# A change to a kernel

A Trainium2 kernel in Tile for eight cores. Each change is traced through the code before it is run; then its result is given, and at the end why.

## The inputs

From the reference program:

~~~python
kernel_name = 'mk_prb_d1_jaxref_r4_d07222'
~~~

The reference program's inputs, by name, type and shape, before any split over the cores:

~~~text
L0_attn_h_t: bfloat16 [8, 1024, 256]
L0_attn_W_DQ: bfloat16 [256, 32]
L0_attn_b_DQ: bfloat16 [32]
L0_attn_W_UQ: bfloat16 [32, 1024]
L0_attn_b_UQ: bfloat16 [1024]
L0_attn_W_DKV: bfloat16 [256, 32]
L0_attn_b_DKV: bfloat16 [32]
L0_attn_W_UK: bfloat16 [32, 1024]
L0_attn_b_UK: bfloat16 [1024]
L0_attn_W_UV: bfloat16 [32, 1024]
L0_attn_b_UV: bfloat16 [1024]
L0_attn_W_QR: bfloat16 [32, 256]
L0_attn_b_QR: bfloat16 [256]
L0_attn_W_KR: bfloat16 [256, 32]
L0_attn_b_KR: bfloat16 [32]
L0_attn_W_O: bfloat16 [1024, 256]
L0_attn_b_O: bfloat16 [256]
L0_ffn_g_info: bfloat16 [12, 2, 256]
L0_ffn_W_qkv: bfloat16 [256, 768]
L0_ffn_W_proj: bfloat16 [256, 256]
L0_ffn_b_proj: bfloat16 [256]
~~~

## The kernel

This version passes the check below. Parts that the changes do not touch are left out, as marked.

~~~python
import math
import concourse.bass as bass
import concourse.tile as tile
from concourse import mybir
from concourse.masks import make_identity
F32 = mybir.dt.float32
F16 = mybir.dt.float16
BF16 = mybir.dt.bfloat16
I32 = mybir.dt.int32
AF = mybir.ActivationFunctionType
ALU = mybir.AluOpType
AX = mybir.AxisListType
NT = 8
NH = 8
# ... lines 15 to 21 stand in the diff
    return {"L0_attn_h_t": (("core_a", "core_b", "hbm"), None, None)}
def kernel(tc, ins, outs):
    nc = tc.nc
# ... lines 25 to 28 left out
    with contextlib.ExitStack() as st:
        cp = st.enter_context(tc.sbuf_pool(name="const", bufs=1))
        wp = st.enter_context(tc.sbuf_pool(name="work", bufs=2))
        ep = st.enter_context(tc.sbuf_pool(name="ep", bufs=1))
# ... lines 33 to 39 stand in the diff
            return ps_a.tile(shape, dt, tag="acc", name="acc")
        x_sb = cp.tile([128, NT, 256], BF16, name="x_sb")
        xv = I("h_t")[0].rearrange("(p n) d -> p n d", n=NT)
# ... lines 43 to 46 left out
        wqkv = cp.tile([128, 2, 768], BF16, name="wqkv")
# ... lines 48 to 60 left out
        wuq = cp.tile([33, 1024], BF16, name="wuq")
        nc.sync.dma_start(out=wuq[0:32, :], in_=I("W_UQ")[:, :])
        nc.sync.dma_start(out=wuq[32:33, :], in_=I("b_UQ").rearrange("(o d) -> o d", o=1))
        wuk = cp.tile([32, 1024], BF16, name="wuk")
        nc.sync.dma_start(out=wuk[:], in_=I("W_UK")[:, :])
        wuv = cp.tile([33, 1024], BF16, name="wuv")
# ... lines 67 to 73 left out
        wpj = cp.tile([128, 2, 256], BF16, name="wpj")
# ... lines 75 to 78 left out
        id16 = cp.tile([128, 128], F16, name="id16")
# ... lines 80 to 84 left out
        id32 = cp.tile([128, 128], F32, name="id32")
# ... lines 86 to 88 left out
        eps_t = cp.tile([128, 1], F32, name="eps_t")
        nc.vector.memset(eps_t[:], EPS)
        mEO = cp.tile([128, 2], F32, name="mEO")
# ... lines 92 to 103 stand in the diff
        nmr = cp.tile([128, NT], F32, name="nmr")
        xn = ep.tile([128, NT, 256], F16, tag="E", bufs=EB, name="xn")
        xnT = cp.tile([128, 2, 1024], F16, name="xnT")
        for n in range(NT):
# ... lines 108 to 113 stand in the diff
        for n in (0, 1, 2, 3, 4, 5, 6, 7):
            eng = nc.vector if n in (0, 1, 2, 6) else nc.gpsimd
            eng.tensor_scalar(out=xn[:, n, :], in0=x_sb[:, n, :], scalar1=rstd[:, n:n + 1],
                              scalar2=nmr[:, n:n + 1], op0=ALU.mult, op1=ALU.add)
        def wq_pad(g, qk):
            nc.gpsimd.tensor_copy(
                out=wqp[:, qk, :, 4 * g:4 * g + 4, 0:16],
                in_=wqkv[:, :, qk * 256 + 64 * g:qk * 256 + 64 * g + 64].rearrange("p k (h d) -> p k h d", d=16))
        wq_pad(0, 1)
        wq_pad(0, 0)
        def tr_quarter(u):
            pt = psm([128, 2, 256], F16)
            for j in range(2):
                for k in range(2):
# ... lines 128 to 139 stand in the diff
                                 start=(k == 0), stop=(k == 1))
# ... lines 141 to 146 stand in the diff
                    nc.scalar.activation(out=o_[:, sl], in_=p[:, 0:w], func=AF.Identity, scale=mEO[:, 1:2],
                                         bias=cEO[:, 1:2])
                else:
                    nc.vector.tensor_scalar(out=o_[:, sl], in0=p[:, 0:w], scalar1=mEO[:, 1:2], scalar2=cEO[:, 1:2],
                                            op0=ALU.mult, op1=ALU.add)
        def quarter(u):
# ... lines 153 to 201 stand in the diff
                    hd = 2 * j + eo
                    for qb in range(2):
                        for r in range(2):
                            rs = slice(64 * r, 64 * r + 64)
                            nc.tensor.matmul(out=acc[r][:, hd, qb, :, :], lhsT=et[rs, j, b, qb * 128:(qb + 1) * 128],
                                             rhs=va[rs, kb, 4 * g + hd, :, :],
                                             start=(first and b == 0 and j == 0 and qb == 0),
                                             stop=(last and b == 1 and j == 1 and qb == 1), skip_group_check=True)
            if eo == 1:
# ... lines 211 to 226 stand in the diff
                                        in1=zr[:, :, :, :, None].broadcast_to([128, 4, 2, 2, 16]), op=ALU.mult)
                nc.gpsimd.tensor_tensor(
                    out=of[:, 2 * c:2 * c + 2, 64 * g:64 * g + 64].rearrange("p q (h d) -> p h q d", d=16),
                    in0=o1[:, :, :, 0, :], in1=o1[:, :, :, 1, :], op=ALU.add)
# ... lines 231 to 243 stand in the diff
            for k in range(nk):
                for qb in range(nb):
                    nc.tensor.matmul(out=acc[:, h % 4, qb, :], lhsT=et[:, k, qb * 128:(qb + 1) * 128],
# ... lines 247 to 252 left out
            hq = h // 4
            zr = wp.tile([128, 4, nb], F32, tag="zr2", name="zr2")
# ... lines 255 to 273 left out
        ss = cp.tile([128, NT, FH], F32, name="ss")
        vraw = cp.tile([128, NT, 256], F16, name="vraw")
        bkvr16 = cp.tile([1, 48], F16, name="bkvr16")
        sims = cp.tile([128, 3, NT], F32, name="sims")
        vm = cp.tile([128, NT, 34], F16, name="vm")
        mall = cp.tile([128, 8, 2], F32, name="mall")
        selk = cp.tile([128, NT, 2], F32, name="selk")
        selq = cp.tile([128, NT, 2], F32, name="selq")
        unsel = cp.tile([128, NT, 2], F32, name="unsel")
# ... lines 283 to 288 stand in the diff
            qss = wp.tile([128, FH], F32, tag="qss", bufs=1, name="qss")
            nc.vector.tensor_reduce(out=qss[:], in_=qgf[:].rearrange("p (h d) -> p h d", d=16), axis=AX.X, op=ALU.add)
            qsr = rsqrt(qss, [128, FH], "qg")
            for k in range(2):
                tmp = wp.tile([128, 256], F32, tag="wgt", name="wgt")
                nc.gpsimd.tensor_tensor(out=tmp[:], in0=wqkv[:, k, 0:256], in1=qg[:], op=ALU.mult)
                tmr = wp.tile([128, FH], F32, tag="wgr", name="wgr")
                nc.vector.tensor_reduce(out=tmr[:], in_=tmp[:].rearrange("p (h d) -> p h d", d=16), axis=AX.X, op=ALU.add)
                nc.vector.tensor_tensor(out=wg[:, k, 0:16], in0=tmr[:], in1=qsr[:], op=ALU.mult)
                nc.gpsimd.tensor_copy(out=wg[:, k, 16:48], in_=wcat[:, k, 0:32])
            nc.vector.memset(bkvr16[:], 0.0)
            nc.vector.tensor_copy(out=bkvr16[:, 16:48], in_=bkvr[:])
        def f_sim(n):
# ... lines 302 to 311 stand in the diff
                                 start=(n == 0 and k == 0), stop=False, skip_group_check=True)
# ... lines 313 to 323 stand in the diff
            cs = cp.tile([128, NT, FH], F32, name="cs")
            nc.vector.tensor_tensor(out=cs[:], in0=pd[:, :, 0:16], in1=rn[:], op=ALU.mult)
            nc.vector.tensor_reduce(out=sims[:, 2, :], in_=cs[:], axis=AX.X, op=ALU.add)
# ... lines 327 to 329 left out
            mm = cp.tile([128, 2], F32, name="mm")
            nc.vector.tensor_reduce(out=mm[:], in_=sims[:, 0:2, :], axis=AX.X, op=ALU.max)
            with tc.collective(replica_groups=[list(range(8))], shared_outs=[mall[:]], sems=1) as cc:
# ... lines 333 to 352 stand in the diff
            nc.vector.tensor_copy(out=ma[:], in_=pt[:])
            thr = cp.tile([128, 1], F32, name="thr")
            nc.vector.tensor_scalar(out=thr[:], in0=ma[:, 0:1], scalar1=ma[:, 1:2], scalar2=0.9, op0=ALU.add, op1=ALU.mult)
# ... lines 356 to 359 left out
            nc.vector.tensor_copy(out=selq[:], in_=selk[:])
            nc.vector.memset(selk[0:1, 0:5, :], 1.0)
            nc.vector.memset(selq[0:1, 0:5, :], 0.5)
# ... lines 363 to 369 stand in the diff
            nc.vector.tensor_scalar(out=unsel[:], in0=selq[:], scalar1=0.25, scalar2=None, op0=ALU.is_lt)
# ... lines 371 to 378 stand in the diff
        aw = cp.tile([33, NH, 64], F16, name="aw")
        nw = cp.tile([128, 2, 256], F16, name="nw")
# ... lines 381 to 389 stand in the diff
            p = psm([128, NH, 34], BF16)
            for h in range(NH):
                nc.tensor.transpose(out=p[:, h, 0:r], in_=src[0:r, h * 128:(h + 1) * 128], identity=idb[0:r, 0:r])
            nc.vector.tensor_copy(out=dst[:, :, 0:r], in_=p[:, :, 0:r])
        def f_aw():
            p = psm([33, NH, 32])
            for h in range(NH):
                nc.tensor.matmul(out=p[:, h, :], lhsT=uqT[:, h, 0:33], rhs=ukT[:, h, 0:32], start=True, stop=True)
# ... lines 398 to 423 stand in the diff
                h = 4 * c + j
                nc.tensor.matmul(out=p[32 * j:32 * j + 32, :], lhsT=uvT[:, h, 0:32], rhs=wo[:, h, :],
                                 start=True, stop=True)
            nc.vector.tensor_copy(out=nw[:, c, :], in_=p[:])
        def f_bias():
            p = psm([1, 256])
            for h in range(NH):
                nc.tensor.matmul(out=p[:], lhsT=uvT[:, h, 32:33], rhs=wo[:, h, :], start=(h == 0), stop=(h == NH - 1))
            nc.vector.tensor_tensor(out=btmp[:], in0=brow[:, 0, :], in1=brow[:, 1, :], op=ALU.add)
# ... lines 433 to 463 stand in the diff
            g1 = ep.tile([128, 4, 256], F32, tag="E", bufs=EB, name="g1")
            a, b = g1[:, 0, :], g1[:, 1, :]
# ... lines 466 to 477 left out
        def f_guard2():
# ... lines 479 to 483 left out
        def f_guard3():
            bad = nc.values_load(flag[0:1, 0:1], engines=(mybir.EngineType.PE, mybir.EngineType.Activation,
                                                          mybir.EngineType.DVE))
            with tc.If(bad > 0, preferred_fallthrough_block=False):
# ... lines 488 to 502 left out
                for g in range(4):
# ... lines 504 to 506 left out
                    for j in range(4):
                        rs = slice(64 * (j // 2), 64 * (j // 2) + 64)
                        h = 4 * g + j
                        for n in range(NT):
# ... lines 511 to 516 left out
                            for s in range(2):
# ... lines 518 to 535 left out
                                else:
                                    nc.vector.scalar_tensor_tensor(out=of[:, n, 16 * h:16 * h + 16], in0=pB[:, 0:16],
# ... lines 538 to 569 stand in the diff
            with tc.collective(replica_groups=[list(range(8))], shared_outs=[rv[:]], sems=1) as cc:
                (recv,) = cc.sems
# ... lines 572 to 671 stand in the diff
~~~

## The check

Each version is built for the chip and then run in the instruction-level simulator with its race detector on. The run must end, and the outputs must be finite and agree with the reference within bounds. A version can fail by a data race, a semaphore race, a deadlock, NaN or inf, wrong values, a read of memory that it has not written, or a refusal by the build. The simulator fills memory that was never written with NaN and refuses most reads of bytes that still belong to an earlier tile. Tile gives a tile its slot at its first write; tiles of one tag take their slots in the order in which the code first writes them, while other ready work may be reordered; a deadlock over slots is found when the kernel is built.

## Change 1, to the kernel above

~~~diff
--- before.py
+++ after.py
@@ -15,7 +15,7 @@
 FH = 16
 SCALE = 1.0 / math.sqrt(160.0)
 EPS = 1e-5
-EB = 21
+EB = 20
 SHIFT = 20.0
 SLOT = 904.0
 def input_shard_spec():
@@ -33,7 +33,9 @@
         ps_s = st.enter_context(tc.psum_pool(name="ps_s", bufs=2))
         ps_m = st.enter_context(tc.psum_pool(name="ps_m", bufs=2))
         ps_a = st.enter_context(tc.psum_pool(name="ps_a", bufs=2))
-        st.enter_context(tc.manual_schedule(engines={mybir.EngineType.PE, mybir.EngineType.Activation}))
+        PE, ACT, DVE = mybir.EngineType.PE, mybir.EngineType.Activation, mybir.EngineType.DVE
+        first = contextlib.ExitStack()
+        first.enter_context(tc.manual_schedule(engines={PE, ACT}))
         def psm(shape, dt=F32):
             return ps_m.tile(shape, dt, tag="mx", name="mx")
         def psa(shape, dt=F32):
@@ -92,12 +94,6 @@
         nc.vector.memset(mEO[:], 0.0)
         for j in range(4):
             nc.vector.memset(mEO[32 * j:32 * j + 32, j % 2:j % 2 + 1], 1.0)
-        c1 = cp.tile([128, 1], F32, name="c1")
-        nc.vector.tensor_tensor(out=c1[:], in0=id32[:, 16:17], in1=id32[:, 48:49], op=ALU.add)
-        nc.vector.tensor_tensor(out=c1[:], in0=c1[:], in1=id32[:, 80:81], op=ALU.add)
-        nc.vector.tensor_tensor(out=c1[:], in0=c1[:], in1=id32[:, 112:113], op=ALU.add)
-        cEO = cp.tile([128, 2], F32, name="cEO")
-        nc.vector.tensor_scalar(out=cEO[:], in0=mEO[:], scalar1=c1[:], scalar2=-4.0 * SHIFT, op0=ALU.mult, op1=ALU.mult)
         mv = cp.tile([128, NT, 2], F32, name="mv")
         std = cp.tile([128, NT], F32, name="std")
         rstd = cp.tile([128, NT], F32, name="rstd")
@@ -108,6 +104,12 @@
             stt = wp.tile([128, 6], F32, tag="bn", bufs=4, name="bn")
             nc.vector.bn_stats(out=stt[:], in_=x_sb[:, n, :])
             nc.vector.bn_aggr(out=mv[:, n, :], in_=stt[:])
+        c1 = cp.tile([128, 1], F32, name="c1")
+        nc.vector.tensor_tensor(out=c1[:], in0=id32[:, 16:17], in1=id32[:, 48:49], op=ALU.add)
+        nc.vector.tensor_tensor(out=c1[:], in0=c1[:], in1=id32[:, 80:81], op=ALU.add)
+        nc.vector.tensor_tensor(out=c1[:], in0=c1[:], in1=id32[:, 112:113], op=ALU.add)
+        cEO = cp.tile([128, 2], F32, name="cEO")
+        nc.vector.tensor_scalar(out=cEO[:], in0=mEO[:], scalar1=c1[:], scalar2=-4.0 * SHIFT, op0=ALU.mult, op1=ALU.mult)
         nc.scalar.activation(out=std[:], in_=mv[:, :, 1], func=AF.Sqrt, bias=eps_t[:], scale=1.0)
         nc.vector.reciprocal(out=rstd[:], in_=std[:])
         nc.vector.scalar_tensor_tensor(out=nmr[:], in0=mv[:, :, 0], scalar=-1.0, in1=rstd[:], op0=ALU.mult, op1=ALU.mult)
@@ -128,12 +130,12 @@
                     nc.tensor.transpose(out=pt[:, k, j * 128:(j + 1) * 128],
                                         in_=xn[:, 2 * u + j, k * 128:(k + 1) * 128], identity=id16[:])
             nc.vector.tensor_copy(out=xnT[:, :, u * 256:(u + 1) * 256], in_=pt[:])
-        qT = cp.tile([128, 2, 1024], F16, name="qT")
-        kE = cp.tile([128, 2, 1024], F16, name="kE")
-        kO = cp.tile([128, 2, 1024], F16, name="kO")
-        def ffn_qk(g, qk, lo, w, act=False, dst=None, pool=psm):
+        qT = cp.tile([128, 4, 1024], F16, name="qT")
+        kE = cp.tile([128, 4, 1024], F16, name="kE")
+        kO = cp.tile([128, 4, 1024], F16, name="kO")
+        def ffn_qk(g, qk, lo, w, act=False, dst=None, pool=psm, pm=False):
             sl = slice(lo, lo + w)
-            q_, e_, o_ = dst or (qT[:, g % 2, :], kE[:, g % 2, :], kO[:, g % 2, :])
+            q_, e_, o_ = dst or (qT[:, g, :], kE[:, g, :], kO[:, g, :])
             p = pool([128, 512])
             for k in range(2):
                 nc.tensor.matmul(out=p[:, 0:w], lhsT=wqp[:, qk, k, 4 * g:4 * g + 4, :], rhs=xnT[:, k, sl],
@@ -141,6 +143,13 @@
             if qk == 0:
                 nc.vector.tensor_scalar(out=q_[:, sl], in0=p[:, 0:w], scalar1=c1[:], scalar2=None, op0=ALU.add)
             else:
+                if pm:
+                    kt = wp.tile([128, 256], F16, tag="kt", name="kt")
+                    nc.vector.tensor_copy(out=kt[:], in_=p[:, 0:w])
+                    for i, o in enumerate((e_, o_)):
+                        nc.gpsimd.tensor_scalar(out=o[:, sl], in0=kt[:], scalar1=mEO[:, i:i + 1],
+                                                scalar2=cEO[:, i:i + 1], op0=ALU.mult, op1=ALU.add)
+                    return
                 nc.vector.tensor_scalar(out=e_[:, sl], in0=p[:, 0:w], scalar1=mEO[:, 0:1], scalar2=cEO[:, 0:1],
                                         op0=ALU.mult, op1=ALU.add)
                 if act:
@@ -153,49 +162,47 @@
             tr_quarter(u)
             ffn_qk(0, 1, 256 * u, 256, act=(u == 0))
             ffn_qk(0, 0, 256 * u, 256)
-        def ffn_idx(m):
-            i = m // 2
-            return i // 16, (i // 4) % 4, i % 4, m % 2
-        def mla_idx(m):
-            a = m - 128
-            if a < 48:
-                return 256 * (a // 16), 256, (a % 16) // 2, 4 * (a % 2), 4
-            a -= 48
-            return 768 + 128 * (a // 8), 128, a % 8, 0, 8
+        def ffn_block(chunks):
+            return [("f", g, c, kp, eo) for g in range(4) for c in chunks for kp in range(4) for eo in range(2)]
+        def mla_block(q0, nq):
+            nk = 1024 // nq
+            return [("m", q0, nq, h, k0, nk) for h in range(NH) for k0 in range(0, NT, nk)]
+        seq = (ffn_block((0, 1)) + mla_block(0, 256) + ffn_block((2,)) + mla_block(256, 256) + ffn_block((3,))
+               + mla_block(512, 256) + mla_block(768, 128) + mla_block(896, 128))
         E = {}
         def s_half(m):
             if m % 2 == 0:
                 E[m // 2] = ep.tile([128, 2, 1024], BF16, tag="E", bufs=EB, name="E")
             et = E[m // 2]
             sc = ps_s.tile([128, 1024], F32, tag="s", name="s")
-            if m < 128:
-                g, c, kp, eo = ffn_idx(m)
+            if seq[m][0] == "f":
+                _, g, c, kp, eo = seq[m]
                 kk = kE if eo == 0 else kO
                 v = sc[:].rearrange("p (j b q) -> p j b q", j=2, b=2)
                 for b in range(2):
                     kb = 2 * kp + b
                     for j in range(2):
-                        nc.tensor.matmul(out=v[:, j, b, :], lhsT=kk[64 * j:64 * j + 64, g % 2, kb * 128:(kb + 1) * 128],
-                                         rhs=qT[64 * j:64 * j + 64, g % 2, c * 256:(c + 1) * 256], start=True, stop=True)
+                        nc.tensor.matmul(out=v[:, j, b, :], lhsT=kk[64 * j:64 * j + 64, g, kb * 128:(kb + 1) * 128],
+                                         rhs=qT[64 * j:64 * j + 64, g, c * 256:(c + 1) * 256], start=True, stop=True)
                 nc.scalar.activation(out=et[:, m % 2, :], in_=sc[:], func=AF.Exp, scale=0.25)
             else:
-                q0, nq, h, k0, nk = mla_idx(m)
+                _, q0, nq, h, k0, nk = seq[m]
                 v = sc[:].rearrange("p (k q) -> p k q", k=nk)
                 for k in range(nk):
                     kb = k0 + k
-                    nc.tensor.matmul(out=v[:, k, :], lhsT=ka[:, kb * 128:(kb + 1) * 128], rhs=qa[:, h, q0:q0 + nq],
+                    nc.tensor.matmul(out=v[:, k, :], lhsT=ka[:, kb * 128:(kb + 1) * 128], rhs=qa[:, h, q0 % 512:q0 % 512 + nq],
                                      start=True, stop=True)
                 nc.scalar.activation(out=et[:, m % 2, :], in_=sc[:], func=AF.Exp)
         accs = {}
         zall = cp.tile([128, 16, 4, 2, 2], F32, name="zall")
         def av_ffn(m):
-            g, c, kp, eo = ffn_idx(m)
+            _, g, c, kp, eo = seq[m]
             et = E[m // 2][:, eo, :].rearrange("p (j b q) -> p j b q", j=2, b=2)
             first = kp == 0 and eo == 0
             last = kp == 3 and eo == 1
             if first:
-                accs["f"] = [psa([128, 4, 2, 2, 17]) for _ in range(2)]
-            acc = accs["f"]
+                accs["f"] = [psa([128, 512]) for _ in range(2)]
+            acc = [a[:, 0:272].rearrange("p (h q s d) -> p h q s d", h=4, q=2, s=2) for a in accs["f"]]
             for b in range(2):
                 kb = 2 * kp + b
                 for j in range(2):
@@ -211,16 +218,16 @@
                 E.pop(m // 2)
             if last:
                 fa = wp.tile([128, 4, 2, 2, 17], F32, tag="fa", name="fa")
-                nc.vector.tensor_copy(out=fa[:], in_=acc[0][:])
+                nc.vector.tensor_copy(out=fa[:], in_=acc[0])
                 fs = wp.tile([128, 4, 2, 2, 17], F32, tag="fs", name="fs")
-                nc.vector.tensor_tensor(out=fs[:], in0=acc[1][:], in1=fa[:], op=ALU.add)
+                nc.vector.tensor_tensor(out=fs[:], in0=acc[1], in1=fa[:], op=ALU.add)
                 z = zall[:, 4 * g + c, :, :, :]
                 nc.gpsimd.tensor_copy(out=z, in_=fs[:, :, :, :, 16])
                 zc = wp.tile([128, 4, 2, 2], F32, tag="zc", name="zc")
                 nc.vector.tensor_scalar(out=zc[:], in0=fs[:, :, :, :, 16], scalar1=1e-30, scalar2=None, op0=ALU.max)
                 zr = wp.tile([128, 4, 2, 2], F32, tag="zr", name="zr")
                 nc.vector.reciprocal(out=zr[:], in_=zc[:])
-                nc.vector.tensor_tensor(out=zr[:], in0=zr[:],
+                nc.gpsimd.tensor_tensor(out=zr[:], in0=zr[:],
                                         in1=selq[:, None, 2 * c:2 * c + 2, :].broadcast_to([128, 4, 2, 2]), op=ALU.mult)
                 o1 = wp.tile([128, 4, 2, 2, 16], F32, tag="o1", name="o1")
                 nc.gpsimd.tensor_tensor(out=o1[:], in0=fs[:, :, :, :, 0:16],
@@ -231,13 +238,13 @@
             return last
         uns = {}
         def av_mla(m):
-            q0, nq, h, k0, nk = mla_idx(m)
+            _, q0, nq, h, k0, nk = seq[m]
             nb = nq // 128
             et = E[m // 2][:, m % 2, :].rearrange("p (k q) -> p k q", k=nk)
             first = h % 4 == 0 and k0 == 0
             last = h % 4 == 3 and k0 + nk == NT
             if h == 0 and k0 == 0:
-                uns[q0] = wp.tile([128, 2, 256], F16, tag="un", name="un")
+                uns[q0] = wp.tile([128, 2, 256], F16, tag="un", bufs=5, name="un")
             if first:
                 accs["m"] = psa([128, 4, nb, 34])
             acc = accs["m"]
@@ -283,6 +290,7 @@
         va = cp.tile([128, NT, FH, 2, 17], BF16, name="va")
         of = cp.tile([128, NT, 256], F16, name="of")
         pdt = {}
+        sqs = {}
         def f_wg():
             qgf = wp.tile([128, 256], F32, tag="qgf", bufs=1, name="qgf")
             nc.gpsimd.tensor_tensor(out=qgf[:], in0=qg[:], in1=qg[:], op=ALU.mult)
@@ -302,10 +310,9 @@
             if n == 0:
                 pdt[0] = psa([128, NT, 48])
             pd = pdt[0]
-            pqv = psm([128, 2, 256])
-            for k in range(2):
-                nc.tensor.matmul(out=pqv[:], lhsT=xnT[:, k, n * 128:(n + 1) * 128],
-                                 rhs=wqkv[:, k, :].rearrange("p (c d) -> p c d", d=256)[:, 0:3:2, :],
+            p = psm([128, 256])
+            for k in range(2):
+                nc.tensor.matmul(out=p[:], lhsT=xnT[:, k, n * 128:(n + 1) * 128], rhs=wqkv[:, k, 0:256],
                                  start=(k == 0), stop=(k == 1))
             for k in range(2):
                 nc.tensor.matmul(out=pd[:, n, :], lhsT=xnT[:, k, n * 128:(n + 1) * 128], rhs=wg[:, k, :],
@@ -313,11 +320,18 @@
             nc.tensor.matmul(out=pd[:, n, :], lhsT=ones[:, :], rhs=bkvr16[:, :],
                              start=False, stop=(n == NT - 1), skip_group_check=True)
             qv = wp.tile([128, 256], F16, tag="qv", name="qv")
-            nc.vector.tensor_copy(out=qv[:], in_=pqv[:, 0, :])
-            nc.vector.tensor_copy(out=vraw[:, n, :], in_=pqv[:, 1, :])
-            sq = wp.tile([128, 256], F32, tag="sq", name="sq")
-            nc.gpsimd.tensor_tensor(out=sq[:], in0=qv[:], in1=qv[:], op=ALU.mult)
-            nc.vector.tensor_reduce(out=ss[:, n, :], in_=sq[:].rearrange("p (h d) -> p h d", d=16), axis=AX.X, op=ALU.add)
+            nc.vector.tensor_copy(out=qv[:], in_=p[:])
+            sqs[n] = wp.tile([128, 256], F32, tag="sq", bufs=3, name="sq")
+            nc.gpsimd.tensor_tensor(out=sqs[n][:], in0=qv[:], in1=qv[:], op=ALU.mult)
+        def f_simr(n):
+            nc.vector.tensor_reduce(out=ss[:, n, :], in_=sqs[n][:].rearrange("p (h d) -> p h d", d=16), axis=AX.X,
+                                    op=ALU.add)
+        def f_v(n):
+            p = psm([128, 256])
+            for k in range(2):
+                nc.tensor.matmul(out=p[:], lhsT=xnT[:, k, n * 128:(n + 1) * 128], rhs=wqkv[:, k, 512:768],
+                                 start=(k == 0), stop=(k == 1))
+            nc.vector.tensor_copy(out=vraw[:, n, :], in_=p[:])
         def f_simx():
             pd = pdt[0]
             rn = rsqrt(ss, [128, NT, FH], "rn")
@@ -333,20 +347,20 @@
                 (recv,) = cc.sems
                 cc.remote_dma_broadcast_einops(mall[:], mm[:], remote_sem=recv, repeat="R p f -> S p R f")
                 cc.wait_inc(recv, 16, acquire=[mall[:]])
-            nc.vector.memset(vm[:, :, 32:34], 1.0)
             nc.vector.tensor_copy(out=vm[:, :, 0:32], in_=pd[:, :, 16:48])
         mg = cp.tile([128, 2], F32, name="mg")
         m22 = cp.tile([2, 2], F32, name="m22")
+        ones32 = cp.tile([2, 128], F32, name="ones32")
+        mp = {}
+        def f_mask0():
+            nc.vector.tensor_reduce(out=mg[:], in_=mall[:].rearrange("p r f -> p f r"), axis=AX.X, op=ALU.max)
         def f_mask1():
-            nc.vector.tensor_reduce(out=mg[:], in_=mall[:].rearrange("p r f -> p f r"), axis=AX.X, op=ALU.max)
             pt = psm([2, 128])
             nc.tensor.transpose(out=pt[:], in_=mg[:], identity=id32[:])
             m2 = cp.tile([2, 1], F32, name="m2")
             nc.vector.tensor_reduce(out=m2[:], in_=pt[:], axis=AX.X, op=ALU.max)
             nc.vector.tensor_scalar(out=m22[:], in0=id32[0:2, 0:2], scalar1=m2[:], scalar2=None, op0=ALU.mult)
         def f_mask2():
-            ones32 = cp.tile([2, 128], F32, name="ones32")
-            nc.vector.memset(ones32[:], 1.0)
             pt = psm([128, 2])
             nc.tensor.matmul(out=pt[:], lhsT=ones32[:], rhs=m22[:], start=True, stop=True)
             ma = cp.tile([128, 2], F32, name="ma")
@@ -363,7 +377,7 @@
             for n in range(NT):
                 nc.gpsimd.tensor_copy(out=va[:, n, :, :, 16], in_=selk[:, n, None, :].broadcast_to([128, FH, 2]))
                 for s in range(2):
-                    eng = nc.vector if (s == 0 or n < 4) else nc.gpsimd
+                    eng = nc.vector if (s == 0 and (n < 2 or n % 2 == 0)) or (s == 1 and n < 1) else nc.gpsimd
                     eng.tensor_scalar(out=va[:, n, :, s, 0:16],
                                       in0=vraw[:, n, :].rearrange("p (h d) -> p h d", d=16),
                                       scalar1=selk[:, n, s:s + 1], scalar2=0.0, op0=ALU.mult, op1=ALU.add)
@@ -371,8 +385,8 @@
         ka = cp.tile([128, 1024], F16, name="ka")
         k2 = cp.tile([128, 1024], F16, name="k2")
         cq = cp.tile([33, 1024], F16, name="cq")
-        qa = cp.tile([128, NH, 1024], F16, name="qa")
-        q2 = cp.tile([128, 4, 1024], F16, name="q2")
+        qa = cp.tile([128, NH, 512], F16, name="qa")
+        q2 = cp.tile([128, 4, 512], F16, name="q2")
         uqT = cp.tile([128, NH, 34], BF16, name="uqT")
         ukT = cp.tile([128, NH, 34], BF16, name="ukT")
         uvT = cp.tile([128, NH, 34], BF16, name="uvT")
@@ -381,9 +395,11 @@
         bias = cp.tile([1, 256], F16, name="bias")
         btmp = cp.tile([1, 256], F32, name="btmp")
         def f_memsets():
+            nc.gpsimd.memset(ones32[:], 1.0)
             nc.gpsimd.memset(cq[32:33, :], 1.0)
             nc.gpsimd.memset(ka[64:128, :].bitcast(F32), 0.0)
             nc.gpsimd.memset(ka[64:65, :], 1.0)
+            nc.gpsimd.memset(vm[:, :, 32:34], 1.0)
             for h in range(NH):
                 nc.gpsimd.memset(qa[64:128, h, :].bitcast(F32), 0.0)
         def f_wT(src, dst, r):
@@ -398,26 +414,30 @@
             nc.vector.tensor_scalar(out=aw[:, :, 0:32], in0=p[:], scalar1=SCALE, scalar2=None, op0=ALU.mult)
             nc.vector.tensor_scalar(out=aw[:, :, 32:64], in0=wqr[:].rearrange("p (h d) -> p h d", d=32),
                                     scalar1=SCALE, scalar2=None, op0=ALU.mult)
-        def f_k(hf):
-            sl = slice(hf * 512, (hf + 1) * 512)
-            p = psm([128, 512])
+        def f_k(u):
+            sl = slice(u * 256, (u + 1) * 256)
+            p = psm([128, 256])
             for k in range(2):
                 nc.tensor.matmul(out=p[:], lhsT=wcat[:, k, 0:128], rhs=xnT[:, k, sl], start=(k == 0), stop=(k == 1))
             nc.vector.tensor_scalar(out=k2[:, sl], in0=p[:], scalar1=bkv[:], scalar2=None, op0=ALU.add)
-            nc.sync.dma_start(out=ka[0:64, sl], in_=k2[0:64, sl])
-        def f_c(hf):
-            sl = slice(hf * 512, (hf + 1) * 512)
-            p = psm([32, 512])
+            if u % 2 == 1:
+                s2 = slice((u - 1) * 256, (u + 1) * 256)
+                nc.sync.dma_start(out=ka[0:64, s2], in_=k2[0:64, s2])
+        def f_c(u):
+            sl = slice(u * 256, (u + 1) * 256)
+            p = psm([32, 256])
             for k in range(2):
                 nc.tensor.matmul(out=p[:], lhsT=wcat[:, k, 128:160], rhs=xnT[:, k, sl], start=(k == 0), stop=(k == 1))
             nc.vector.tensor_scalar(out=cq[0:32, sl], in0=p[:], scalar1=bdq[:], scalar2=None, op0=ALU.add)
-        def f_q(hp, hf):
-            sl = slice(hf * 512, (hf + 1) * 512)
-            p = psm([128, 512])
+        def f_q(hp, c):
+            sl, dl = slice(c * 256, (c + 1) * 256), slice((c % 2) * 256, (c % 2) * 256 + 256)
+            p = psm([128, 256])
             nc.tensor.matmul(out=p[:], lhsT=aw[:, 2 * hp:2 * hp + 2, :], rhs=cq[:, sl], start=True, stop=True)
-            nc.vector.tensor_copy(out=q2[:, hp, sl], in_=p[:])
+            nc.vector.tensor_copy(out=q2[:, hp, dl], in_=p[:])
+        def f_qd(hp, c):
+            dl = slice((c % 2) * 256, (c % 2) * 256 + 256)
             for j in range(2):
-                nc.sync.dma_start(out=qa[0:64, 2 * hp + j, sl], in_=q2[64 * j:64 * j + 64, hp, sl])
+                nc.sync.dma_start(out=qa[0:64, 2 * hp + j, dl], in_=q2[64 * j:64 * j + 64, hp, dl])
         def f_nw(c):
             p = psm([128, 256])
             for j in range(4):
@@ -433,31 +453,30 @@
             nc.vector.tensor_tensor(out=bias[:], in0=p[:], in1=btmp[:], op=ALU.add)
         nmT = cp.tile([NH, 1024], F16, name="nmT")
         nmq = {}
-        def f_max(qb, hp, t, wide):
+        def f_max(qb, hp, t):
             if hp == 0 and t == 0:
                 nmq[qb] = wp.tile([128, NH, 2], F32, tag="nm2", name="nm2")
             nm2 = nmq[qb]
-            qs, ts = slice(qb * 128, (qb + 1) * 128), slice(t * 512, (t + 1) * 512)
+            qs, ts = slice(qb % 4 * 128, qb % 4 * 128 + 128), slice(t * 512, (t + 1) * 512)
             ps = [psm([128, 512]) for _ in range(2)]
             for j in range(2):
-                if wide:
-                    nc.tensor.matmul(out=ps[j][:], lhsT=qa[:, 2 * hp + j, qs], rhs=ka[:, ts], start=True, stop=True)
-                else:
-                    nc.tensor.matmul(out=ps[j][:], lhsT=q2[64 * j:64 * j + 64, hp, qs], rhs=k2[64 * j:64 * j + 64, ts],
-                                     start=True, stop=True)
+                nc.tensor.matmul(out=ps[j][:], lhsT=q2[64 * j:64 * j + 64, hp, qs], rhs=k2[64 * j:64 * j + 64, ts],
+                                 start=True, stop=True)
             for j in range(2):
                 nc.vector.tensor_reduce(out=nm2[:, 2 * hp + j, t:t + 1], in_=ps[j][:], axis=AX.X, op=ALU.max, negate=True)
+        nms = {}
+        def f_nm(qb):
+            nms[qb] = wp.tile([128, NH], F16, tag="nm", name="nm")
+            with nc.allow_low_precision(reason="softmax shift rounded to fp16"):
+                nc.vector.tensor_reduce(out=nms[qb][:], in_=nmq[qb][:], axis=AX.X, op=ALU.min)
         def f_maxT(qb):
-            nm = wp.tile([128, NH], F16, tag="nm", name="nm")
-            with nc.allow_low_precision(reason="softmax shift rounded to fp16"):
-                nc.vector.tensor_reduce(out=nm[:], in_=nmq[qb][:], axis=AX.X, op=ALU.min)
             pt = psm([NH, 128], F16)
-            nc.tensor.transpose(out=pt[:], in_=nm[:], identity=id16[:])
+            nc.tensor.transpose(out=pt[:], in_=nms[qb][:], identity=id16[:])
             nc.vector.tensor_copy(out=nmT[:, qb * 128:(qb + 1) * 128], in_=pt[:])
-            if qb % 2 == 1:
-                sl = slice((qb - 1) * 128, (qb + 1) * 128)
-                for hh in range(NH):
-                    nc.sync.dma_start(out=qa[64:65, hh, sl], in_=nmT[hh:hh + 1, sl])
+        def f_maxD(c):
+            dl = slice((c % 2) * 256, (c % 2) * 256 + 256)
+            for hh in range(NH):
+                nc.sync.dma_start(out=qa[64:65, hh, dl], in_=nmT[hh:hh + 1, c * 256:(c + 1) * 256])
         flag = cp.tile([1, 1], I32, name="flag")
         gd = {}
         def f_guard1():
@@ -538,32 +557,36 @@
                                                                    scalar=sc[:, 3:4], in1=o0[:], op0=ALU.mult, op1=ALU.add)
         parts = {}
         ots = {}
-        def f_partT(n):
+        uts = {}
+        def f_ofT(n):
             pt = psm([128, 2, 128], F16)
             for k in range(2):
                 nc.tensor.transpose(out=pt[:, k, :], in_=of[:, n, k * 128:(k + 1) * 128], identity=id16[:])
             ots[n] = wp.tile([128, 2, 128], F16, tag="ot", bufs=3, name="ot")
             nc.vector.tensor_copy(out=ots[n][:], in_=pt[:])
+        def f_unT(q0, qb, k):
+            pt = psm([128, 128], F16)
+            nc.tensor.transpose(out=pt[:], in_=uns[q0][:, qb, k * 128:(k + 1) * 128], identity=id16[:])
+            uts[q0 // 128 + qb, k] = wp.tile([128, 128], F16, tag="ut", bufs=6, name="ut")
+            nc.vector.tensor_copy(out=uts[q0 // 128 + qb, k][:], in_=pt[:])
+        def mm_ffn(p, n, **kw):
+            for k in range(2):
+                nc.tensor.matmul(out=p[:], lhsT=ots[n][:, k, :], rhs=wpj[:, k, :], start=(k == 0),
+                                 stop=(k == 1 and kw["stop"]))
+        def mm_mla(p, n, **kw):
+            for k in range(2):
+                nc.tensor.matmul(out=p[:], lhsT=uts[n, k][:], rhs=nw[:, k, :], start=(k == 0),
+                                 stop=(k == 1 and kw["stop"]))
         def f_part(n):
             if n % 4 == 0:
                 parts[n // 4] = ep.tile([128, 4, 256], F32, tag="E", bufs=EB, name="part")
             p = psm([128, 256])
-            for k in range(2):
-                nc.tensor.matmul(out=p[:], lhsT=ots[n][:, k, :], rhs=wpj[:, k, :], start=(k == 0), stop=False)
+            (mm_mla if n < 4 else mm_ffn)(p, n, stop=False)
             nc.tensor.matmul(out=p[:], lhsT=ones[:], rhs=bias[:], start=False, stop=True)
             nc.vector.tensor_tensor(out=parts[n // 4][:, n % 4, :], in0=p[:], in1=x_sb[:, n, :], op=ALU.add)
-        uts = {}
-        pos_ = {}
-        def f_outT(q0, qb, k):
-            pt = psm([128, 128], F16)
-            nc.tensor.transpose(out=pt[:], in_=uns[q0][:, qb, k * 128:(k + 1) * 128], identity=id16[:])
-            uts[q0, qb, k] = wp.tile([128, 128], F16, tag="ut", bufs=5, name="ut")
-            nc.vector.tensor_copy(out=uts[q0, qb, k][:], in_=pt[:])
-        def f_out(q0, qb):
-            n = q0 // 128 + qb
+        def f_out(n):
             p = psm([128, 256])
-            for k in range(2):
-                nc.tensor.matmul(out=p[:], lhsT=uts[q0, qb, k][:], rhs=nw[:, k, :], start=(k == 0), stop=(k == 1))
+            (mm_ffn if n < 4 else mm_mla)(p, n, stop=True)
             res = wp.tile([128, 256], BF16, tag="res", bufs=3, name="res")
             nc.vector.tensor_tensor(out=res[:], in0=p[:], in1=parts[n // 4][:, n % 4, :], op=ALU.add)
             rv = ep.tile([128, 8, 256], BF16, tag="E", bufs=EB, name="rv")
@@ -572,100 +595,206 @@
                 cc.remote_dma_broadcast_einops(rv[:], res[:], remote_sem=recv, repeat="R p f -> S p R f")
                 cc.wait_inc(recv, 16, acquire=[rv[:]])
             nc.sync.dma_start(out=out.rearrange("r (p n) d -> p r n d", n=NT)[:, :, n, :], in_=rv[:])
+        class Job:
+            def __init__(self, slot, dl, pe, banks, dve, f, mode=128, tol=120, key=None, after=(), gap=1):
+                self.slot, self.dl, self.pe, self.banks, self.dve, self.f, self.mode, self.tol = (
+                    slot, dl, pe, banks, dve, f, mode, tol)
+                self.key, self.after, self.gap = key, after, gap
+            def ready(self, m):
+                return self.slot <= m and all(k in done and done[k] + self.gap <= m for k in self.after)
         jobs = []
+        done = {}
+        def add(*a, **k):
+            jobs.append(Job(*a, **k))
+        M = dict(pe=0.0, dve=0.0, mode=64, exp=[-904.0, -904.0], bank=[0.0, 0.0], acc=0.0, av=0, av_ok=1 << 30)
+        def switch(mode):
+            if M["mode"] != mode:
+                M["pe"] += 109
+                M["mode"] = mode
+        def dve_ops(t, costs):
+            for c in costs:
+                M["dve"] = max(M["dve"], t + 100) + c
+            return M["dve"]
+        def fits(j, limit):
+            t = M["pe"]
+            if j.banks:
+                t = max(t, sorted(M["bank"])[j.banks - 1] + 60)
+            sw = 0 if M["mode"] == j.mode or not j.pe else 109 * (2 if j.mode == 128 and limit[1] == 64 else 1)
+            return t + sw + j.pe <= limit[0] + j.tol
+        def run(j):
+            if j.pe:
+                switch(j.mode)
+            if j.banks:
+                M["pe"] = max(M["pe"], sorted(M["bank"])[j.banks - 1] + 60)
+            M["pe"] += j.pe
+            j.f()
+            done[j.key] = M["m"]
+            end = dve_ops(M["pe"], j.dve)
+            if j.banks:
+                bk = sorted(M["bank"])
+                for i in range(j.banks):
+                    bk[i] = end if j.banks == 1 else end - 600 * (j.banks - 1 - i)
+                M["bank"] = bk
+        first_slot = {0: 64, 1: 112, 2: 160, 3: 176}
         for u in range(1, 4):
-            jobs.append((2 * u - 2, 1200, 1400, lambda u=u: quarter(u)))
-        jobs.append((3, 0, 1500, f_wg))
+            add(2 * u - 2, 2 * u, 260, 1, [330], lambda u=u: tr_quarter(u))
+            add(2 * u - 2, 2 * u, 280, 1, [330, 330], lambda u=u: ffn_qk(0, 1, 256 * u, 256))
+        add(2, 7, 280, 1, [330], lambda: ffn_qk(0, 0, 256, 256))
         for n in range(NT):
-            jobs.append((5 + n, 850, 1000, lambda n=n: f_sim(n)))
-        jobs.append((13, 0, 5000, f_simx))
-        jobs.append((13, 0, 0, lambda: [wq_pad(g, qk) for g in range(1, 4) for qk in (1, 0)]))
-        jobs.append((13, 0, 0, f_memsets))
-        jobs += [(14, 650, 400, lambda: f_wT(wuq, uqT, 33)), (14, 650, 400, lambda: f_wT(wuk, ukT, 32)),
-                 (16, 600, 500, f_aw)]
-        jobs += [(16 + hf, 750, 660, lambda hf=hf: f_c(hf)) for hf in range(2)]
-        jobs += [(18 + hf, 750, 660, lambda hf=hf: f_k(hf)) for hf in range(2)]
-        jobs += [(20 + 2 * hf + qk, 750, 1200 if qk else 600, lambda qk=qk, hf=hf: ffn_qk(1, qk, 512 * hf, 512))
-                 for hf in range(2) for qk in (1, 0)]
-        MASK = 24
-        jobs.append((MASK, 300, 300, f_mask1))
-        jobs.append((MASK + 1, 300, 4000, f_mask2))
-        AV0 = MASK + 4
-        jobs += [(25, 490, 600, lambda hp=hp: f_q(hp, 0)) for hp in range(4)]
-        jobs += [(60 + 2 * hp, 490, 600, lambda hp=hp: f_q(hp, 1)) for hp in range(4)]
-        for g in (2, 3):
-            jobs += [(32 * g - 20 + 2 * (2 * hf + (1 - qk)), 750, 1200 if qk else 600,
-                      lambda qk=qk, hf=hf, g=g: ffn_qk(g, qk, 512 * hf, 512)) for hf in range(2) for qk in (1, 0)]
-        jobs += [(70, 650, 400, lambda: f_wT(wuv, uvT, 33)), (72, 700, 300, lambda: f_nw(0)),
-                 (73, 700, 300, lambda: f_nw(1)), (74, 900, 600, f_bias)]
-        jobs.sort(key=lambda j: j[0])
+            add(3 + n, 99, 380, 1, [330], lambda n=n: f_sim(n), tol=250, key=("sim", n))
+            add(5 + n, 99, 0, 0, [335], lambda n=n: f_simr(n), key=("simr", n), after=[("sim", n)], gap=2)
+        SX = 16
+        add(SX, 99, 0, 0, [4800], f_simx, key="simx", after=[("simr", n) for n in range(NT)], gap=0)
+        add(4, 99, 0, 0, [], lambda: [wq_pad(1, qk) for qk in (1, 0)])
+        add(16, 99, 0, 0, [], lambda: [wq_pad(g, qk) for g in (2, 3) for qk in (1, 0)])
+        add(12, 99, 0, 0, [], f_memsets)
+        for g in range(1, 4):
+            for u in range(4):
+                add(16 * g - 9 + u, 16 * g + 2 * u - 1, 280, 1, [330], lambda g=g, u=u: ffn_qk(g, 1, 256 * u, 256, pm=True))
+            add(16 * g - 8, 16 * g - 1, 280, 1, [330], lambda g=g: ffn_qk(g, 0, 0, 256))
+            add(16 * g - 2, 16 * g + 7, 280, 1, [330], lambda g=g: ffn_qk(g, 0, 256, 256))
+        for n in range(NT):
+            add(12 + n, 99, 280, 1, [330], lambda n=n: f_v(n), tol=200, key=("v", n))
+        MK = 25
+        add(MK, 99, 0, 0, [85], f_mask0, key="m0", after=["simx"], gap=8)
+        add(MK + 1, 99, 60, 1, [200, 130], f_mask1, key="m1", after=["m0"])
+        add(MK + 2, 99, 60, 1, [70, 130, 200, 80, 80, 18, 18, 196, 196, 196, 196, 196, 80], f_mask2, key="m2", after=["m1"] + [("v", n) for n in range(NT)])
+        add(28, 99, 500, 1, [330], lambda: f_wT(wuq, uqT, 33), tol=250, key="uq")
+        add(29, 99, 500, 1, [330], lambda: f_wT(wuk, ukT, 32), tol=250, key="uk")
+        add(31, 99, 300, 1, [330, 135], f_aw, tol=200, key="aw", after=["uq", "uk"])
+        for u in range(4):
+            add(22 + u, 99, 280, 1, [330], lambda u=u: f_k(u), key=("k", u))
+        for u in range(4):
+            add((24, 26, 70, 120)[u], (99, 99, 92, 140)[u], 280, 1, [330], lambda u=u: f_c(u), key=("c", u))
+        fq0 = {0: 32, 1: 66, 2: 82, 3: 128}
+        for c in range(4):
+            for hp in range(4):
+                def fq(hp=hp, c=c):
+                    f_q(hp, c)
+                    add((0, 0, 81, 129)[c], (60, 104, 150, 170)[c], 0, 0, [], lambda: f_qd(hp, c), key=("qd", hp, c))
+                add(fq0[c] + hp, fq0[c] + 14, 150, 1, [330], fq, key=("q", hp, c), after=["aw", ("c", c)])
+        for g in range(4):
+            add(66 + 2 * g, 78 + 8 * g, 280, 1, [330], lambda g=g: ffn_qk(g, 0, 512, 256))
+            add(112 + 2 * g, 126 + 8 * g, 280, 1, [330], lambda g=g: ffn_qk(g, 0, 768, 256))
+        add(54, 85, 500, 1, [330], lambda: f_wT(wuv, uvT, 33), tol=250, key="uv")
+        add(58, 85, 300, 1, [330], lambda: f_nw(0), tol=200, key="nw0", after=["uv"])
+        add(59, 85, 300, 1, [330], lambda: f_nw(1), tol=200, key="nw1", after=["uv"])
+        add(60, 85, 600, 1, [335, 335], f_bias, tol=250, key="bias", after=["uv"])
         maxes = [(qb, hp, t) for qb in range(NT) for hp in range(4) for t in range(2)]
-        def max_by(m):
-            pts = ((32, 0), (116, 32), (136, 40), (152, 52), (166, 64), (192, 64))
-            for (a, u), (c, v) in zip(pts, pts[1:]):
-                if a <= m < c:
-                    return u + (v - u) * (m - a) / (c - a)
-            return 0
-        def add(slot, pe, dve, f):
-            jobs.append((slot, pe, dve, f))
-            jobs.sort(key=lambda j: j[0])
-        st8 = dict(pe=0.0, dve=0.0, av=0)
         def run_av(m):
-            a = st8["av"]
-            st8["av"] += 1
-            if a < 128:
-                st8["pe"] += 240
-                done = av_ffn(a)
-                if done:
-                    st8["dve"] += 1150
-                if a == 127:
-                    add(m + 2, 0, 1700, f_guard1)
-                    add(m + 5, 100, 300, f_guard2)
-                    add(m + 7, 0, 0, f_guard3)
-                    for n in range(NT):
-                        add(m + 7 + n // 2, 150, 200, lambda n=n: f_partT(n))
-                        add(m + 8 + n // 2, 350, 330, lambda n=n: f_part(n))
-                return done
-            st8["pe"] += 210
+            a = M["av"]
+            M["av"] += 1
+            if seq[a][0] == "f":
+                _, g, c, kp, eo = seq[a]
+                if kp == 0 and eo == 0:
+                    M["pe"] = max(M["pe"], M["acc"] + 60)
+                switch(64)
+                M["pe"] += 205
+                last = av_ffn(a)
+                if last:
+                    M["acc"] = dve_ops(M["pe"], [348, 348])
+                    dve_ops(0, [80, 169])
+                    if g == 3 and c == 3:
+                        add(m + 2, 0, 0, 0, [270] * 4 + [200] * 3 + [335], f_guard1, key="g1")
+                        add(m + 5, 0, 60, 1, [198, 69], f_guard2, key="g2", after=["g1"], gap=3)
+                        add(m + 7, 0, 0, 0, [], f_guard3, key="g3", after=["g2"], gap=2)
+                        for n in range(NT):
+                            add(m + 8 + n, 0, 90, 1, [198], lambda n=n: f_ofT(n), key=("oT", n), after=["g3"])
+                            add(m + 9 + n, 0, 270 if n < 4 else 400, 1, [335],
+                                (lambda n=n: f_out(n)) if n < 4 else (lambda n=n: f_part(n)),
+                                key=("end" if n < 4 else "part", n),
+                                after=[("oT", n), "bias"] + ([("part", n)] if n < 4 else []))
+                return last
+            switch(128)
+            M["pe"] += 205
             fin = av_mla(a)
             if fin:
-                st8["dve"] += 500
+                M["acc"] = dve_ops(M["pe"], [115, 335])
                 q0, nb, hq = fin
                 for qb in range(nb):
-                    add(m + 1 + qb, 71, 150, lambda q0=q0, qb=qb, hq=hq: f_outT(q0, qb, hq))
+                    n = q0 // 128 + qb
+                    add(m + 1, 0, 50, 1, [140], lambda q0=q0, qb=qb, hq=hq: f_unT(q0, qb, hq), key=("uT", n, hq))
                     if hq == 1:
-                        add(m + 2 + qb, 270, 330, lambda q0=q0, qb=qb: f_out(q0, qb))
+                        add(m + 2, 0, 400 if n < 4 else 270, 1, [335],
+                            (lambda n=n: f_part(n)) if n < 4 else (lambda n=n: f_out(n)),
+                            key=("part" if n < 4 else "end", n),
+                            after=[("uT", n, 0), ("uT", n, 1), "nw0", "nw1", "bias"]
+                            + ([] if n < 4 else [("part", n)]))
             return fin is not None
+        def filler():
+            if M["av"] < 192 and seq[M["av"]][0] == "f" and (M["av"] % 8) and "f" in accs:
+                for r in range(2):
+                    nc.tensor.matmul(out=accs["f"][r][:, 272:400], lhsT=kE[64 * r:64 * r + 64, 0, 0:128],
+                                     rhs=qT[64 * r:64 * r + 64, 0, 0:128], start=False, stop=False, skip_group_check=True)
+                M["pe"] += 66
         quarter(0)
+        f_wg()
+        first.close()
+        st.enter_context(tc.manual_schedule(engines={PE, ACT, DVE}))
         for m in range(192):
-            st8["pe"] = max(st8["pe"], m * SLOT)
-            st8["dve"] = max(st8["dve"], m * SLOT)
-            need = max_by(m)
+            kind = 64 if seq[m][0] == "f" else 128
+            nxt = seq[m + 1][0] if m < 191 else "m"
+            M["m"] = m
+            while True:
+                late = [j for j in jobs if j.dl and j.dl <= m]
+                if not late:
+                    break
+                j = next(j for j in late if all(k in done for k in j.after))
+                jobs.remove(j)
+                run(j)
+            switch(kind)
+            cost = 262 if kind == 64 else 524
+            M["pe"] = max(M["pe"], M["exp"][-2] + 60) + cost
+            if seq[m][0] == "m":
+                assert ("mD", seq[m][1] // 256) in done
+                assert all(("qd", hp, seq[m][1] // 256) in done for hp in range(4))
             s_half(m)
-            st8["pe"] += 262 if m < 128 else 400
-            end = (m + 1) * SLOT
-            while jobs and jobs[0][0] <= m and st8["pe"] < end + 300:
-                _, pe, dve, f = jobs.pop(0)
-                st8["pe"] += pe
-                st8["dve"] += dve
-                f()
-            nav = 0
-            while m >= AV0 and st8["av"] <= m - 2 and nav < 3 and st8["pe"] + 150 < end:
-                nav += 1
-                if run_av(m):
+            M["exp"].append(max(M["exp"][-1], M["pe"] + 70) + SLOT)
+            ncost = 262 if nxt == "f" else 524
+            limit = (max(M["exp"][-1], M["exp"][-2] + 60 + ncost) - ncost - 80, kind)
+            eff = 0
+            cand = sorted([j for j in jobs if j.ready(m)], key=lambda j: (j.dl or 0, j.slot))
+            for j in cand:
+                urgent = j.dl and j.dl <= m + 1
+                late = m - j.slot > 6
+                if j.pe == 0 or urgent or fits(j, (limit[0] + (200 if late else 0), limit[1])):
+                    jobs.remove(j)
+                    run(j)
+                    eff += 600 if j.pe else 0
+            if m >= MK + 5:
+                while M["av"] <= m - 2:
+                    a = M["av"]
+                    if seq[a][0] == "f" and seq[a][3] == 0 and seq[a][4] == 0 and M["acc"] + 60 > M["pe"] + 50:
+                        break
+                    if M["pe"] + 205 > limit[0] + (400 if m - a > 34 else 100):
+                        break
+                    run_av(m)
+            if maxes and m >= 30:
+                qb, hp, t = maxes[0]
+                c = qb // 2
+                ready = ("q", hp, c) in done and ("k", 3) in done
+                forced = m + len(maxes) - 16 * (3 - c) + 7 >= first_slot[c]
+                if ready and m >= fq0[c] + 2 and (forced or (fits(Job(0, 0, 270, 2, [], None, mode=64), limit)
+                                                             and M["dve"] < limit[0] + 900)):
+                    maxes.pop(0)
+                    run(Job(0, 0, 270, 2, [598, 598], lambda: f_max(qb, hp, t), mode=64))
+                    eff += 512
+                    if hp == 3 and t == 1:
+                        add(m + 1, first_slot[c] - 5, 0, 0, [85], lambda qb=qb: f_nm(qb), key=("nm", qb))
+                        add(m + 2, first_slot[c] - 4, 60, 1, [67], lambda qb=qb: f_maxT(qb), key=("mT", qb), after=[("nm", qb)])
+                        if qb % 2 == 1:
+                            add({2: 81, 3: 129}.get(c, 0), first_slot[c] - 3, 0, 0, [], lambda c=c: f_maxD(c), key=("mD", c),
+                                after=[("mT", qb - 1), ("mT", qb)])
+            if kind == 64 and eff == 0 and m > MK + 6:
+                filler()
+        M["m"] = 1000
+        while M["av"] < 192 or jobs:
+            if M["av"] < 192:
+                run_av(192)
+            while True:
+                M["m"] += 10
+                j = next((j for j in jobs if j.ready(M["m"])), None)
+                if j is None:
                     break
-            nmx = 64 - len(maxes)
-            while maxes and m >= 32 and (nmx < need or (st8["pe"] + 150 < end and st8["dve"] < end + 600)):
-                if maxes[0][0] >= 4 and m < 70:
-                    break
-                qb, hp, t = maxes.pop(0)
-                f_max(qb, hp, t, wide=(m >= 128))
-                st8["pe"] += 262 if m < 128 else 524
-                st8["dve"] += 1200
-                nmx += 1
-                if hp == 3 and t == 1:
-                    add(m + 2, 250, 150, lambda qb=qb: f_maxT(qb))
-        while st8["av"] < 192:
-            run_av(192)
-            while jobs:
-                jobs.pop(0)[3]()
+                jobs.remove(j)
+                run(j)
~~~

### Trace

1. Diff in order.
 - `EB` 21→20: tag "E", 4 KiB per slot.
 - Manual schedule: PE and ACT inside `first`, then PE, ACT and DVE.
 - `c1`/`cEO` move below the bn loop.
 - `qT`, `kE`, `kO` grow to four groups; `pm` path adds tag "kt" and GpSimd writes.
 - `seq` replaces the index functions; blocks are interleaved.
 - `qa`, `q2` shrink to 512 columns, indexed modulo 512.
 - FFN accumulators become whole banks `[128, 512]`; `filler` writes columns 272:400.
 - `un` bufs 5, `sq` bufs 3, `ut` bufs 6.
 - `f_sim` splits into `f_sim`/`f_simr`/`f_v`; mask, k, c, q, max, part and out are split.
 - A deterministic list scheduler with deadlines and a PE/DVE model replaces the slot loop.

2. Moved `c1`, `cEO`. Their first reader is `ffn_qk` inside `quarter(0)`, issued later than the new place. The scalar Sqrt does not read them. Closed.

3. `seq` length: 64 + 16 + 32 + 16 + 32 + 16 + 8 + 8 = 192. Every FFN group of eight starts at a multiple of 8. MLA blocks begin at 64, 112, 160, 176 and 184, agreeing with `first_slot`. With nq = 256, nk = 4; with nq = 128, nk = 8; each fills `sc` with 1024 columns.

4. Does `qa` at 512 columns lose live data? Block c = 0 is read at slots 64 to 79; c = 2 reuses columns 0:256, and its `f_qd` has slot 81 and its `f_maxD` slot 81. Block c = 1 is read at 112 to 127; c = 3 writes from 129. Column 896 % 512 = 384, so 384:512. Before each MLA `s_half`, the asserts on `("mD", ...)` and `("qd", ...)` require the writers to have been issued. Closed by those asserts and slot numbers.

5. `q2` likewise: `f_q(hp, 2)` starts at 82, after the c = 0 maxes, which the assert at 64 forces; `f_q(hp, 3)` starts at 128, after c = 1 maxes forced before 112. `f_max(4, ...)` requires `("q", hp, 2) in done`. Columns `qb % 4 * 128` match `(c % 2) * 256`. No stale value.

6. Can a deadline raise? `j = next(j for j in late if all(k in done ...))` fails if only blocked jobs are late. For c = 0, q is due at 46 and needs `aw` (slot 31) and `("c", 0)` (slot 24). With q as late as 46, sixteen forced maxes end at 61; at 62 nm, mT and mD run in the late loop, before the assert at 64. It needs about 15 slots of slippage for `aw` to miss 46; the jobs ahead of it do not suggest that much.

7. Filler: `out=accs["f"][r][:, 272:400]`, `start=False`. It runs only when `M["av"] % 8` is nonzero and the next entry is FFN, so the group's start matmul has run and the tile is unread. That start clears the bits of the whole bank on all quadrants, as the Trainium skill's PSUM page states, so the first filler overwrites and later ones add finite values nobody reads. Row half r always writes bank r, as in `av_ffn`, so different row tiles do not meet in one bank. The last group member is av % 8 = 7; after it av % 8 = 0 and no filler touches the released tile.

8. PSUM count: `ps_s` 2 × 2 banks, `ps_m` 2, `ps_a` 2: eight. `pd` (384 fp32) is last read by the `vm` copy in `f_simx`, long before the first `psa` pair at m ≥ 30. DVE reads `acc[0]` into `fa`, then `acc[1]` with SBUF `fa`: one PSUM input.

9. `pm` path: DVE copies `p` to `kt` in SBUF, then GpSimd reads only `kt`, `mEO`, `cEO`. GpSimd never touches PSUM, as that page demands. One F16 rounding occurs either way where the scale is 1; rows 16, 48, 80 and 112 are padding. Values stay.

10. Could the mask come after the first `av_ffn`? av begins at m = 30; `va` is written in `f_mask2`, which is not asserted. It needs `simx` by about m = 20, so the last `f_sim` by about 18. Sims have slots 3 to 10 and cost 380 plus switches; deadline jobs to that point cost roughly 3300, sims 3040, against a sustained spare of about 424 per slot, some 7600 by m = 18. `f_simx` holds the modelled DVE about five slots, after which eight `f_v` at about two a slot still fit before 30. `m0`, `m1`, `m2` then run at about 25, 26, 27, before any av in the same slot. A margin of a few slots remains; open only in arithmetic.

11. Slot cycles, with DVE now in code order. Outside the `tc.If`, a cycle here needs a tile first written while every slot of its tag has a user in that instruction or later in code. PSUM "mx" frees within each function. "nm2" and "nm": two per chunk, with nm running one slot later. "un": five blocks, five slots. "sq": a late `f_simr` delays only GpSimd; `f_simr` follows within two slots or so, and "qv" would need six sims ahead of it.

12. "ut" has six: a block makes four, consumed by its `f_part`/`f_out`. n = 4..7 also wait for `part`, slots after g3; jobs are tried before av in every slot, and the tail loop drains ready jobs before each next av. (7, 0), the seventh, follows `f_out(4)` unless the chain slips.

13. "ot" has three: `end(n)` sits at slot m+9+n, in front of `oT(n+1)` in list order. Three misses of `end(0)` would be needed. In MLA slots, with no bank wait, the worst spare for the first job is at least about 400 with tolerance, which the 400 ns job meets; `late` adds 200.

14. "E": xn leaves early. At m = 30, with no av done, 16 pairs are live of 20. Jobs can starve av until the lag passes 34; then `400 if m - a > 34` lets av run past the limit, and the modelled exp time moves out by about 390 ns a slot, enough for one or two avs. At lag 36, 19 slots are live. `parts[0]` enters only near m = 100. A full ring would block Exp, then PE, and hang if no av that frees a pair stood ahead of the point where PE blocks; the elastic limit is what holds it off.

15. Output sums: n < 4 uses MLA + bias + x in `f_part` and FFN in `f_out`; n ≥ 4 the reverse. `f_ofT` waits for g3, so guard writes to `of` come first. `parts[n // 4]` is made at n = 0 and n = 4, tried first among equals.

16. Space: +12 for qT/kE/kO, −8 `qa`, −4 `q2`, −4 E, +3 `un`, +1 `kt`, +1 `sq`, +0.25 `ut`: about +1.25 KiB. The total cannot be formed.

17. Weighing: data hazards are closed by slots and asserts. The riskiest part is the E ring between m = 30 and 64, held by `400 if m - a > 34`; a miss there could be a hang, ahead of an unwritten `va`. No printed line forces either, so the forecast is a pass.

Verdict before the run: it passes the check (chance of passing: 62 in 100).

### Result

The version passed the check.

## Why change 1 passed

A near version read memory that it had not written, or went out of bounds:

~~~text
concourse.bass_interp.WorkerFailure: Worker process crashed during simulation: 1 (exit code 1), 2 (exit code 1), 3 (exit code 1), 4 (exit code 1), 5 (exit code 1), 6 (exit code 1), 7 (exit code 1), 8 (exit code 1)
Worker 1 raised RuntimeError: Attempt to read data for sbuf tensor nmT_263 (id: 74) accessed memory that's uninitialized
(The other workers' errors are in this exception's `raised`, and on stderr.)
~~~

From that version to this one (the hunks that bear on the fault; 6 others are left out):

~~~diff
--- before.py
+++ after.py
@@ -596,8 +597,12 @@
             nc.sync.dma_start(out=out.rearrange("r (p n) d -> p r n d", n=NT)[:, :, n, :], in_=rv[:])
         class Job:
-            def __init__(self, slot, dl, pe, banks, dve, f, mode=128, tol=120):
+            def __init__(self, slot, dl, pe, banks, dve, f, mode=128, tol=120, key=None, after=(), gap=1):
                 self.slot, self.dl, self.pe, self.banks, self.dve, self.f, self.mode, self.tol = (
                     slot, dl, pe, banks, dve, f, mode, tol)
+                self.key, self.after, self.gap = key, after, gap
+            def ready(self, m):
+                return self.slot <= m and all(k in done and done[k] + self.gap <= m for k in self.after)
         jobs = []
+        done = {}
         def add(*a, **k):
             jobs.append(Job(*a, **k))
@@ -624,4 +629,5 @@
             M["pe"] += j.pe
             j.f()
+            done[j.key] = M["m"]
             end = dve_ops(M["pe"], j.dve)
             if j.banks:
@@ -726,5 +735,10 @@
             kind = 64 if seq[m][0] == "f" else 128
             nxt = seq[m + 1][0] if m < 191 else "m"
-            for j in [j for j in jobs if j.dl and j.dl <= m]:
+            M["m"] = m
+            while True:
+                late = [j for j in jobs if j.dl and j.dl <= m]
+                if not late:
+                    break
+                j = next(j for j in late if all(k in done for k in j.after))
                 jobs.remove(j)
                 run(j)
@@ -732,4 +746,7 @@
             cost = 262 if kind == 64 else 524
             M["pe"] = max(M["pe"], M["exp"][-2] + 60) + cost
+            if seq[m][0] == "m":
+                assert ("mD", seq[m][1] // 256) in done
+                assert all(("qd", hp, seq[m][1] // 256) in done for hp in range(4))
             s_half(m)
             M["exp"].append(max(M["exp"][-1], M["pe"] + 70) + SLOT)
@@ -737,7 +754,5 @@
             limit = (max(M["exp"][-1], M["exp"][-2] + 60 + ncost) - ncost - 80, kind)
             eff = 0
-            i = 0
-            njobs = 0
-            cand = sorted([j for j in jobs if j.slot <= m], key=lambda j: (j.dl or 0, j.slot))
+            cand = sorted([j for j in jobs if j.ready(m)], key=lambda j: (j.dl or 0, j.slot))
             for j in cand:
                 urgent = j.dl and j.dl <= m + 1
@@ -758,7 +773,6 @@
                 qb, hp, t = maxes[0]
                 c = qb // 2
-                ready = (hp, c) in qdone
-                left = 16 - (len(maxes) - 16 * (3 - c))
-                forced = m >= first_slot[c] - 8 - (16 - left) // 2
+                ready = ("q", hp, c) in done and ("k", 3) in done
+                forced = m + len(maxes) - 16 * (3 - c) + 7 >= first_slot[c]
                 if ready and m >= fq0[c] + 2 and (forced or (fits(Job(0, 0, 270, 2, [], None, mode=64), limit)
                                                              and M["dve"] < limit[0] + 900)):
@@ -767,12 +781,20 @@
                     eff += 512
                     if hp == 3 and t == 1:
-                        add(m + 1, 0, 0, 0, [85], lambda qb=qb: f_nm(qb))
-                        add(m + 2, 0, 60, 1, [67], lambda qb=qb: f_maxT(qb))
+                        add(m + 1, first_slot[c] - 5, 0, 0, [85], lambda qb=qb: f_nm(qb), key=("nm", qb))
+                        add(m + 2, first_slot[c] - 4, 60, 1, [67], lambda qb=qb: f_maxT(qb), key=("mT", qb), after=[("nm", qb)])
                         if qb % 2 == 1:
-                            add(max(m + 3, {2: 81, 3: 129}.get(c, 0)), first_slot[c] - 1, 0, 0, [], lambda c=c: f_maxD(c))
+                            add({2: 81, 3: 129}.get(c, 0), first_slot[c] - 3, 0, 0, [], lambda c=c: f_maxD(c), key=("mD", c),
+                                after=[("mT", qb - 1), ("mT", qb)])
             if kind == 64 and eff == 0 and m > MK + 6:
                 filler()
-        while M["av"] < 192:
-            run_av(192)
-            while jobs:
-                jobs.pop(0).f()
+        M["m"] = 1000
+        while M["av"] < 192 or jobs:
+            if M["av"] < 192:
+                run_av(192)
+            while True:
+                M["m"] += 10
+                j = next((j for j in jobs if j.ready(M["m"])), None)
+                if j is None:
+                    break
+                jobs.remove(j)
+                run(j)
~~~

The weakest place is `nmT`. `f_maxT` writes each 128-column half of a chunk, and `f_maxD` sends 256 columns of it to `qa[64:65, ...]`. They are separate jobs, so the Python scheduler decides which is emitted first. A read emitted before its write has nothing to wait for. Waits are derived from the accesses already issued; the simulator's message shows the result.

The near version tied them only by slot numbers. `f_maxT` had no deadline and, with `pe` 60, had to pass `fits`. `f_maxD` had `pe` 0, so from slot `m + 3` (not before 81 or 129 for c = 2 or 3) it always ran, and its deadline `first_slot[c] - 1` ran it unconditionally. Its `forced` rule also allowed the sixteenth max as late as `first_slot[c] - 1`. For c = 0 that is slot 63, so at 64 the late loop would take `f_maxD` before `f_maxT` was even due. The message names `nmT` only; which of the two routes occurred is not printed, and `f_maxD` holds the only printed read of `nmT`.

Here `after=[("mT", qb - 1), ("mT", qb)]` binds `f_maxD`. `ready` and the late loop's `all(k in done for k in j.after)` enforce it, with `done[j.key]` set after `j.f()`. `forced` now ends the maxes by `first_slot[c] - 8` when the chunk's q and k are issued by `first_slot[c] - 23` (with q as late as 46, those of c = 0 end at 61), and `assert ("mD", ...) in done` guards the score matmuls.

On a chip. No chip run of this version is shown, and a pass in the simulator leaves that open.

The trace in hindsight. The forecast was right. Steps 4 and 6 decided it: the `("mD", ...)` assert, and the recounted case of q at 46, maxes 46 to 61, then nm, mT and mD at 62. Neither step asked whether `f_maxD` could precede `f_maxT`, nor quoted the `after=` list that forbids it, so the main risk closed only in passing. Step 13's "about 400 with tolerance", step 10's margin and step 14's elastic limit were estimates. The pass settles the E ring, `ut`, `ot` and the unformed space total, and, in the simulator, the `va` timing.

To carry over. When a scheduling script splits a producer and a consumer into separate jobs, check that the consumer's release, including its deadline path, tests that the producer has been emitted. Slot numbers alone do not ensure it when the producer can be refused for lack of time.
